# A change to a kernel

A Trainium2 kernel in raw Bass. Each change is traced through the code before it is run; then its result is given, and at the end why.

## The inputs

From the reference program:

~~~python
kernel_name = 'mk_perceiver_d1_seqx_r2_b5b8dc'
~~~

The reference program's inputs, by name, type and shape:

~~~text
x: float32 [2, 128, 2048]
ctx_4096: float32 [2, 2048, 2048]
L0_xattn_x1_scale: float32 [1]
L0_xattn_x1_zp: float32 [1]
L0_xattn_x2_scale: float32 [1]
L0_xattn_x2_zp: float32 [1]
L0_attn_Wq: float32 [2048, 2048]
L0_attn_Wkv: float32 [2048, 128]
L0_attn_Wo: float32 [2048, 2048]
L0_ffn_qweight: int32 [256, 2048]
L0_ffn_qzeros: int32 [16, 256]
L0_ffn_scales: float32 [16, 2048]
L0_ffn_bias: float32 [2048]
~~~

## The kernel

This version passes the check below. Parts that the changes do not touch are left out, as marked.

~~~python
import numpy as np
import concourse.bass as bass
from concourse import mybir
from contextlib import ExitStack
F32 = mybir.dt.float32
F32R = mybir.dt.float32r
BF16 = mybir.dt.bfloat16
U8 = mybir.dt.uint8
U16 = mybir.dt.uint16
I32 = mybir.dt.int32
ALU = mybir.AluOpType
ACT = mybir.ActivationFunctionType
AXX = mybir.AxisListType.X
P = 128
B = 2
D = 2048
KT = D // P
CH = 512
NCH = D // CH
HEADS = 32
DH = D // HEADS
GRP = 4
PAIRS = KT // GRP
UNITS = B * GRP
EPS = 1e-5
QSHIFT = 128.0
MASKED = -3.0e38
RING = 4
CTX_RING = 2 * RING
Q8 = 8
BITS = 4
GROUPSIZE = 128
QROWS = D * BITS // 32
HALVES = QROWS // P
PACK = 32 // BITS
PER_GROUP = GROUPSIZE // PACK
CTX_TILES = B * KT
GROUPS = D // GROUPSIZE
NPAIR = KT // 2
CBLK = 32
W_Q, W_O, W_F, W_END = 0, 16, 32, 48
USED = list(range(W_O + 3)) + [W_O + 4, W_O + 3] + list(range(W_O + 5, W_END))
def slot_of(w):
    return w % RING if w < W_O else (w - W_O) % (RING + 1)
def before_in_slot(w):
    if w < W_O + RING:
        return w - RING
    return W_O - 1 if w == W_O + RING else w - RING - 1
def slopes():
    start = 2.0 ** (-2.0 ** (-(np.log2(HEADS) - 3)))
    return [float(np.float32(start ** (i + 1))) for i in range(HEADS)]
def perceiver(nc, x, ctx_in, s1, z1, s2, z2, wq, wkv, wo, qweight, qzeros, scales, bias, out):
    ctx_pairs = ctx_in.rearrange("b (t p e) n -> (b t) p e n", p=P, e=2)
# ... lines 54 to 56 left out
    with ExitStack() as ec:
        def sb(name, shape, dt):
            return ec.enter_context(nc.sbuf_tensor(name, shape, dt))
        def sem(name):
            return ec.enter_context(nc.semaphore(name))
        resid = sb("resid", [P, B, D], F32)
        work = sb("work", [P, B, D], F32)
        with nc.sbuf_tensor("nib_pad", [P, D], F32), nc.sbuf_tensor("nib_a", [P, D], F32) as nib_a, \
                nc.sbuf_tensor("raw_fifth", [P, D], F32) as raw_fifth, \
                nc.sbuf_tensor("corr_r", [P, D], F32R) as corr_r:
            pass
        with nc.sbuf_tensor("corr_pad", [P, 3, D], F32), nc.sbuf_tensor("corr_rows", [P, D], F32) as corr_rows:
# ... lines 69 to 71 left out
        with nc.sbuf_tensor("ctx_more", [P, RING, D], F32) as ctx_more:
            pass
        w_hi = sb("w_hi", [P, RING, D], F32R)
        with nc.sbuf_tensor("raw", [P, RING, D], F32) as raw:
            pass
        w_lo = sb("w_lo", [P, RING, D], F32R)
        scale = sb("scale", [P, HALVES, D], F32)
        with nc.sbuf_tensor("a16", [P, B, D], BF16) as a16, nc.sbuf_tensor("a8", [P, B, D], U8) as a8:
            pass
        with nc.sbuf_tensor("kv_pad", [P, D], F32), nc.sbuf_tensor("kv_raw", [P, D], F32) as kv_raw, \
                nc.sbuf_tensor("at", [P, KT, B * P], BF16) as at, nc.sbuf_tensor("q16", [P, 2, D], BF16) as q16:
            pass
        hd = sb("hd", [P, 2, KT, B * P], F32R)
        hd_hi, hd_lo = hd[:, 0], hd[:, 1]
        with nc.sbuf_tensor("q8", [P, Q8, D], U8) as q8:
            pass
        with nc.sbuf_tensor("packed", [P, HALVES, D], I32) as packed:
            pass
        qt = sb("qt", [P, B, CH], F32)
        prob_t = sb("prob_t", [P, 2, 2 * CH], F32)
        k_rep = sb("k_rep", [P, B, 2, P], F32)
        v_rep = sb("v_rep", [P, B, 4, DH], F32)
        with nc.sbuf_tensor("sel", [P, NCH, P], F32R) as sel, nc.sbuf_tensor("colsum_hi", [P, CH], F32R) as colsum_hi, \
                nc.sbuf_tensor("colsum", [P, CH], F32R) as colsum:
# ... lines 96 to 133 left out
        dif_lo = sb("dif_lo", [P, 1], F32)
        kq = work[:, 0, 0:CH]
        kq_mask = work[:, 0, CH:2 * CH]
        prob_slots = [work[:, 1, 0:D // 2], work[:, 1, D // 2:D], work[:, 0, D // 2:D]]
        corr = corr_rows[:]
        corr_z = nib_a[:]
        corr_up = work[:, 0].bitcast(F32R)
        nib_slots = [nib_a[:], packed[:, 1], work[:, 0]] + [(nib_a[:], work[:, 1], work[:, 0])[m % 3]
                                                           for m in range(3, NPAIR)]
        zraw = kv_t[:].bitcast(I32)
        rsum_t = sums_hi[:]
        kv_hi_t = hd_hi.rearrange("p k m -> p (k m)")[:, 0:D]
        kv_lo_t = hd_hi.rearrange("p k m -> p (k m)")[:, D:2 * D]
        hi_slots = [w_hi[:, s] for s in range(RING)] + [xt_hi.rearrange("p k m -> p (k m)")[:, 0:D]]
        lo_slots = [w_lo[:, s] for s in range(RING)] + [xt_lo.rearrange("p k m -> p (k m)")[:, 0:D]]
        raw_slots = [raw[:, s] for s in range(RING)] + [raw_fifth[:]]
        ctx_slots = [raw[:, s] for s in range(RING)] + [ctx_more[:, s] for s in range(RING)]
        ctx_pair_slots = [t[:, s:s + 2] for t in (raw, ctx_more) for s in (0, 2)]
        bank = ec.enter_context(nc.psum_tensor("bank", [P, 8, CH], F32))
        x_loaded = [sem(f"x_loaded{b}") for b in range(B)]
        prm_loaded = sem("prm_loaded")
        prm_spread = sem("prm_spread")
        wkv_loaded = sem("wkv_loaded")
        ctx_loaded = [sem(f"ctx_loaded{s}") for s in range(CTX_RING // 2)]
        ctx_last = [sem(f"ctx_last{e}") for e in range(2)]
        w_loaded = [sem(f"w_loaded{s}") for s in range(RING + 1)]
        packed_loaded = [sem(f"packed_loaded{h}") for h in range(HALVES)]
        scales_loaded = [sem(f"scales_loaded{h}") for h in range(HALVES)]
        corr_loaded = sem("corr_loaded")
        bias_loaded = sem("bias_loaded")
        k_dup = sem("k_dup")
        v_dup = sem("v_dup")
        stored = sem("stored")
        idents_set = sem("idents_set")
        eps_set = sem("eps_set")
        pool_step = sem("pool_step")
        kq_set = sem("kq_set")
        dve_step = sem("dve_step")
        prm_set = sem("prm_set")
        var_set = sem("var_set")
        sd_set = sem("sd_set")
        a16_set = sem("a16_set")
        norm1 = sem("norm1")
        a8_set = sem("a8_set")
        at_done = sem("at_done")
        at_set = sem("at_set")
        ctx_q = sem("ctx_q")
        ctx_c = sem("ctx_c")
        ctx_mm = sem("ctx_mm")
        sel_rows = sem("sel_rows")
        sel_set = sem("sel_set")
        colsum_out = sem("colsum_out")
        ctx_done = sem("ctx_done")
        resid1 = sem("resid1")
        norm_set = sem("norm_set")
        tr_done = sem("tr_done")
        hi_out = sem("hi_out")
        lo_out = sem("lo_out")
        w_hi_set = sem("w_hi_set")
        w_lo_set = sem("w_lo_set")
        w_lo_pool = sem("w_lo_pool")
        f_hi_set = sem("f_hi_set")
        f_lo_set = sem("f_lo_set")
        kv_hi_set = sem("kv_hi_set")
        kv_lo_set = sem("kv_lo_set")
        w_used = sem("w_used")
        q_done = sem("q_done")
        kv_done = sem("kv_done")
        kv_out = sem("kv_out")
        vt_done = sem("vt_done")
        v_out = sem("v_out")
        qt_set = sem("qt_set")
        score_done = sem("score_done")
        score_out = sem("score_out")
        mx_set = sem("mx_set")
        exp_done = sem("exp_done")
        prob_set = sem("prob_set")
        prob_t_set = sem("prob_t_set")
        av_done = sem("av_done")
        masks_set = sem("masks_set")
        corr_zero = sem("corr_zero")
        corr_set = sem("corr_set")
        corr_hi = sem("corr_hi")
        corr_split = sem("corr_split")
        nib_set = sem("nib_set")
        scale_hi_set = sem("scale_hi_set")
        scale_set = sem("scale_set")
        d8_set = sem("d8_set")
        rs_sum = sem("rs_sum")
        rs_rows = sem("rs_rows")
        rs_done = sem("rs_done")
        rs_set = sem("rs_set")
        rs_out = sem("rs_out")
        o_done = sem("o_done")
        resid2 = sem("resid2")
        ffn_done = sem("ffn_done")
        final_set = sem("final_set")
        block = ec.enter_context(nc.Block())
        sl = slopes()
        COLSUM_BANK = (4, 3)
        CTX_ORDER = ((3, 0, 1, 2), (0, 1, 2, 3))
        AT_BANK = 6
        Q_BANK = ((0, 1), (2, 3), (0, 1), (2, 3))
        KV_BANK = 7
        BLOCK_BANK = 4
        BLK = 32
        O_BANK = ((0, 1), (2, 3), (0, 1), (6, 7))
        def heads_at(b):
            return bank[:, BLOCK_BANK:BLOCK_BANK + 4, (2 + b) * P:(3 + b) * P]
        def tr_bank(n, g):
            if n == 0:
                return g % 3
            return (1, 2, 3, 5)[g] if n == 1 else 4 * (n % B) + g
        def nibble_values(m, e):
            return nib_slots[m].bitcast(BF16).rearrange("p (n e) -> p n e", e=2)[:, :, e]
        def arrivals(w):
            return 16 * sum(slot_of(v) == slot_of(w) for v in range(w + 1))
        def sum_copies(b):
            return group_sum[:, b, CBLK:3 * CBLK].rearrange("p (k c) -> p k c", k=2)[:, :, 0:GROUPS]
        def sums_twice(b):
            return group_sum[:, b, 0:GROUPS].unsqueeze(1).to_broadcast([P, 2, GROUPS])
        def slot_free(engine, w):
            if w >= RING:
                engine.wait_ge(w_used, USED.index(before_in_slot(w)) + 1)
        def attention_over(engine):
            engine.wait_ge(lo_out, 4 * B + UNITS)
        @block.sync
        def _(sp):
            sp.dma_start(resid[:, 0, :], x[0]).then_inc(x_loaded[0], 16)
            for i in range(CTX_TILES // 2 - 1):
                s = i % len(ctx_pair_slots)
                if i == 3:
                    sp.dma_start(resid[:, 1, :], x[1]).then_inc(x_loaded[1], 16)
                if 2 * i >= CTX_RING:
                    sp.wait_ge(ctx_q, 2 * i - CTX_RING + 2)
                sp.dma_start(ctx_pair_slots[s], ctx_pairs[i]).then_inc(ctx_loaded[s], 16)
            for e in range(2):
                i = CTX_TILES - 2 + e
                sp.wait_ge(ctx_q, i - CTX_RING + 1)
                sp.dma_start(ctx_slots[i % CTX_RING], ctx_pairs[i // 2, :, e]).then_inc(ctx_last[e], 16)
            def load_granule(rows, base, w):
                slot_free(sp, w)
                n, kq = divmod(w - base, 4)
                sp.dma_start(raw_slots[slot_of(w)].rearrange("p (t n) -> p t n", t=4),
                             rows[:, 4 * kq:4 * kq + 4, n * CH:(n + 1) * CH]).then_inc(w_loaded[slot_of(w)], 16)
            for w in range(W_Q, W_O):
                if w < RING:
                    sp.wait_ge(ctx_q, CTX_TILES - CTX_RING + w + 1)
                if w == RING:
                    sp.wait_ge(a16_set, 2)
                    sp.dma_start(kv_raw[:].rearrange("p (t n) -> p t n", t=KT), wkv_rows).then_inc(wkv_loaded, 16)
                load_granule(wq_rows, W_Q, w)
                if w in (9, 13):
                    h = (w - 9) // 4
                    for i in range(GROUPS // HALVES):
                        g = h * (GROUPS // HALVES) + i
                        sp.dma_start(scale[i * PER_GROUP:(i + 1) * PER_GROUP, h, :],
                                     scales[g:g + 1, :].to_broadcast([PER_GROUP, D])).then_inc(scales_loaded[h], 16)
            for w in range(W_O, W_O + 12):
                load_granule(wo_rows, W_O, USED[w])
                if w == W_O + RING:
                    sp.wait_ge(corr_zero, 1)
                    for blk in range(3):
                        r = slice(CBLK * blk, CBLK * blk + GROUPS)
                        sp.dma_start(zraw[r, :], qzeros).then_inc(corr_loaded, 16)
                        sp.dma_start(corr[r, :], scales).then_inc(corr_loaded, 16)
            sp.wait_ge(corr_set, 1)
            for blk in range(2):
                sp.dma_start(corr[CBLK * blk + GROUPS:CBLK * blk + GROUPS + 1, :],
                             bias.unsqueeze(0)).then_inc(bias_loaded, 16)
            for w in range(W_O + 12, W_O + 14):
                load_granule(wo_rows, W_O, w)
            attention_over(sp)
            sp.dma_start(packed[:, 0, :], qweight[0:P, :]).then_inc(packed_loaded[0], 16)
            load_granule(wo_rows, W_O, W_O + 14)
            load_granule(wo_rows, W_O, W_O + 15)
            sp.wait_ge(f_lo_set, 4)
            sp.dma_start(packed[:, 1, :], qweight[P:2 * P, :]).then_inc(packed_loaded[1], 16)
            for b in range(B):
                for n in range(NCH):
                    c = slice(n * CH, (n + 1) * CH)
                    sp.wait_ge(final_set, NCH * b + n + 1)
                    sp.dma_start(out[b, :, c], resid[:, b, c]).then_inc(stored, 16)
            sp.wait_ge(stored, 16 * B * NCH)
        @block.gpsimd
        def _(pool):
            steps = [0]
            def link(ins):
                steps[0] += 1
                ins.then_inc(pool_step, 1)
                pool.wait_ge(pool_step, steps[0])
            nc.gpsimd.memset(one_cols[:], 1.0).then_inc(idents_set, 1)
            nc.gpsimd.memset(eps_col[:], EPS / 4).then_inc(eps_set, 1)
            link(nc.gpsimd.memset(ident16[:], 0.0))
            nc.gpsimd.affine_select(out=ident16[:], in_=ident16[:], compare_op=ALU.not_equal, fill=1.0, base=0,
                                    pattern=[[-1, P]], channel_multiplier=1).then_inc(idents_set, 1)
            nc.gpsimd.memset(ones16[:], 1.0).then_inc(idents_set, 1)
            link(nc.gpsimd.memset(ident[:], 0.0))
            nc.gpsimd.affine_select(out=ident[:], in_=ident[:], compare_op=ALU.not_equal, fill=1.0, base=0,
                                    pattern=[[-1, P]], channel_multiplier=1).then_inc(idents_set, 1)
            nc.gpsimd.iota(row_no[:], pattern=[[0, 1]], base=0, channel_multiplier=1).then_inc(sel_rows, 1)
            link(nc.gpsimd.memset(sel_at[:], 0.0))
            for part in range(2):
                for half in range(2):
                    link(nc.gpsimd.affine_select(out=sel_at[:, part], in_=sel_at[:, part], compare_op=ALU.not_equal,
                                                 fill=1.0, base=-(part + 16 * half), pattern=[[-P // NCH, NCH]],
                                                 channel_multiplier=1))
            nc.gpsimd.memset(sel_col[:], 0.0).then_inc(sel_rows, 1)
            pool.wait_ge(sel_rows, 2)
            for g in range(GRP):
                for r in range(4):
                    for e in range(2):
                        link(nc.gpsimd.memset(slope[BLK * r:BLK * r + BLK, g, e:e + 1], -sl[8 * g + 2 * r + e]))
            link(nc.gpsimd.memset(kv_scale[:], 1.0))
            link(nc.gpsimd.memset(kv_scale[0:DH, :], -DH ** -0.5))
            link(nc.gpsimd.memset(group_sum[:], 0.0))
            for blk in range(2):
                link(nc.gpsimd.memset(group_sum[:, :, CBLK * blk + GROUPS:CBLK * blk + GROUPS + 1], 1.0))
# ... lines 352 to 355 left out
            for w in range(2):
                pool.wait_ge(w_hi_set, w + 1)
                nc.gpsimd.tensor_tensor(lo_slots[w], raw_slots[w], hi_slots[w].bitcast(F32),
                                        ALU.subtract).then_inc(w_lo_pool, 1)
            pool.wait_ge(tr_done, 8)
# ... lines 361 to 363 left out
            for r in range(1, 4):
                rows = slice(BLK * r, BLK * r + BLK)
                link(nc.gpsimd.tensor_scalar(kq[rows], kq[rows], 1.0, float(BLK * r), ALU.mult, ALU.add))
            link(nc.gpsimd.tensor_scalar(kq_mask, kq, 0.0, MASKED, ALU.is_gt, ALU.mult))
            nc.gpsimd.tensor_tensor(kq, kq, kq_mask, ALU.add).then_inc(kq_set, 1)
# ... lines 369 to 373 left out
        def _(act):
            def sqrt_of(n):
                b = n % B
                act.wait_ge(var_set, n + 1)
                nc.scalar.activation(sd2[:, b:b + 1], mv[:, b, 1:2], ACT.Sqrt, bias=eps_col[:],
                                     scale=0.25).then_inc(sd_set, 1)
            def round_ctx(i):
                if i < CTX_TILES - 2:
                    act.wait_ge(ctx_loaded[i // 2 % len(ctx_pair_slots)], 16 * (i // CTX_RING + 1))
                else:
                    act.wait_ge(ctx_last[i % 2], 16)
                if i >= Q8:
                    act.wait_ge(ctx_c, i - Q8 + 1)
                nc.scalar.activation(q8[:, i % Q8], ctx_slots[i % CTX_RING], ACT.Identity, bias=prm[:, 3:4],
                                     scale=inv[:, 2:3]).then_inc(ctx_q, 1)
            def quantise_rows(b):
                act.wait_ge(norm1, b + 1)
                nc.scalar.activation(a8[:, b], work[:, b, :], ACT.Identity, bias=prm[:, 1:2],
                                     scale=inv[:, 0:1]).then_inc(a8_set, 1)
            def upper(n, g):
                b = n % B
                to = xt_hi if n < B else hd_hi
                act.wait_ge(tr_done, 4 * n + g + 1)
                nc.scalar.activation(to[:, 4 * g:4 * g + 4, b * P:(b + 1) * P],
                                     bank[:, tr_bank(n, g), :].rearrange("p (t m) -> p t m", t=4),
                                     ACT.Copy).then_inc(hi_out, 1)
            def upper_w(i):
                w = USED[i]
                s = slot_of(w)
                act.wait_ge(w_loaded[s], arrivals(w))
                if w < RING:
                    act.wait_ge(ctx_q, CTX_TILES - RING + w + 1)
                nc.scalar.activation(hi_slots[s], raw_slots[s], ACT.Copy).then_inc(w_hi_set, 1)
            def upper_scales(h):
                act.wait_ge(scales_loaded[h], 16 * (GROUPS // HALVES))
                nc.scalar.activation(scale_hi[:, h], scale[:, h], ACT.Copy).then_inc(scale_hi_set, 1)
            def exps(u):
                act.wait_ge(mx_set, u + 1)
                prob = prob_slots[u % 3]
                for h in range(2 * PAIRS):
                    c = slice(h * P, (h + 1) * P)
                    ins = nc.scalar.activation(prob[:, c], prob[:, c], ACT.Exp, scale=-1.0,
                                               bias=neg_mx[:, u % 2, h:h + 1], accum_out=den[:, u % 2, h:h + 1])
                ins.then_inc(exp_done, 1)
            def heads_hi(u):
                g, b = divmod(u, B)
                act.wait_ge(av_done, u + 1)
                nc.scalar.activation(hd_hi[:, 4 * g:4 * g + 4, b * P:(b + 1) * P], heads_at(b),
                                     ACT.Copy).then_inc(hi_out, 1)
            for i, p in enumerate((s1, z1, s2, z2)):
# ... lines 424 to 483 left out
            def less_eight(m):
                act.wait_ge(nib_set, m + 1)
                values = nib_slots[m]
                nc.scalar.activation(values.bitcast(BF16), values.bitcast(U16), ACT.Copy,
                                     bias=-8.0).then_inc(d8_set, 1)
# ... lines 489 to 495 left out
            def group_sums(b, groups):
                for g in groups:
                    rows = work[:, b, g * GROUPSIZE:(g + 1) * GROUPSIZE]
                    ins = nc.scalar.activation(rows, rows, ACT.Copy, accum_out=group_sum[:, b, g:g + 1])
                if g == GROUPS - 1:
                    ins.then_inc(rs_sum, 1)
                    act.wait_ge(rs_sum, b + 1)
                    nc.scalar.activation(sum_copies(b), sums_twice(b), ACT.Copy).then_inc(rs_rows, 1)
# ... lines 504 to 519 left out
        def _(dve):
            steps = [0]
            def link(ins):
                steps[0] += 1
                ins.then_inc(dve_step, 1)
                dve.wait_ge(dve_step, steps[0])
            def moments(b, ins):
                link(ins)
                nc.vector.bn_aggr(mv[:, b, :], stats[:, b].rearrange("p c s -> p (c s)")).then_inc(var_set, 1)
            def stats_of(b, n):
                return nc.vector.bn_stats(stats[:, b, n, :], resid[:, b, n * CH:(n + 1) * CH])
            def reciprocal_sd(n):
                b = n % B
                dve.wait_ge(var_set, n + 1)
                nc.vector.tensor_scalar(var4[:, b:b + 1], mv[:, b, 1:2], 0.25, EPS / 4, ALU.mult, ALU.add)
                dve.wait_ge(sd_set, n + 1)
                link(nc.vector.reciprocal(nt[:, 0:1], sd2[:, b:b + 1]))
                link(nc.vector.scalar_tensor_tensor(out=nt[:, 1:2], in0=nt[:, 0:1], scalar=var4[:, b:b + 1],
                                                    in1=sd2[:, b:b + 1], op0=ALU.mult, op1=ALU.add))
                link(nc.vector.reciprocal(rstd[:, b:b + 1], nt[:, 1:2]))
            def normalise(b):
                return nc.vector.tensor_scalar(work[:, b, :], resid[:, b, :], mv[:, b, 0:1], rstd[:, b:b + 1],
                                               ALU.subtract, ALU.mult)
            def remainder(n, g):
                b = n % B
                hi, lo = (xt_hi, xt_lo) if n < B else (hd_hi, hd_lo)
                dve.wait_ge(hi_out, 4 * n + g + 1 + (0 if n < B else UNITS))
                nc.vector.tensor_tensor(lo[:, 4 * g:4 * g + 4, b * P:(b + 1) * P],
                                        bank[:, tr_bank(n, g), :].rearrange("p (t m) -> p t m", t=4),
                                        hi[:, 4 * g:4 * g + 4, b * P:(b + 1) * P].bitcast(F32),
                                        ALU.subtract).then_inc(lo_out, 1)
            def remainder_w(i):
                s = slot_of(USED[i])
                dve.wait_ge(w_hi_set, i + 1)
                nc.vector.tensor_tensor(lo_slots[s], raw_slots[s], hi_slots[s].bitcast(F32),
                                        ALU.subtract).then_inc(w_lo_set, 1)
            dve.wait_ge(prm_spread, 1)
# ... lines 557 to 561 left out
            def selector():
                dve.wait_ge(sel_rows, 2)
                link(nc.vector.tensor_scalar(row_no[:], row_no[:], 16, None, ALU.bitwise_and))
                nc.vector.tensor_scalar(lower_row[:], row_no[:], -1.0 / 16, None, ALU.mult)
                link(nc.vector.tensor_copy(dif_hi[:], dif[:, 1:2]))
                link(nc.vector.tensor_tensor(dif_lo[:], dif[:, 1:2], dif_hi[:].bitcast(F32), ALU.subtract))
                link(nc.vector.tensor_scalar(sel_col[:], sel_at[:, 1], dif_lo[:], None, ALU.mult))
                link(nc.vector.scalar_tensor_tensor(out=sel_col[:], in0=sel_at[:, 0], scalar=dif_hi[:].bitcast(F32),
                                                    in1=sel_col[:], op0=ALU.mult, op1=ALU.add))
                for n in range(NCH):
                    ins = nc.vector.tensor_scalar(sel[:, n, :], ones16[:], sel_col[:, n:n + 1], None, ALU.mult)
                ins.then_inc(sel_set, 1)
            def first_moments(b):
                dve.wait_ge(x_loaded[b], 16)
                for n in range(NCH):
                    ins = stats_of(b, n)
                moments(b, ins)
            def normalise_first(b):
                reciprocal_sd(b)
                normalise(b).then_inc(norm1, 1)
            def shift_first(b):
                dve.wait_ge(a8_set, b + 1)
                nc.vector.tensor_scalar(a16[:, b, :], a8[:, b, :], -QSHIFT, None, ALU.add, ALU.add,
                                        accum_out=rowsum[:, b:b + 1]).then_inc(a16_set, 1)
                dve.wait_ge(a16_set, b + 1)
            def add_row_term(b):
                link(nc.vector.tensor_scalar(rowterm[:, b:b + 1], rowsum[:, b:b + 1], dif[:, 3:4], kdd[:],
                                             ALU.mult, ALU.add))
                link(nc.vector.tensor_scalar(rowterm[:, b:b + 1], rowterm[:, b:b + 1], ss[:], None, ALU.mult))
                link(nc.vector.tensor_scalar(resid[:, b, :], resid[:, b, :], rowterm[:, b:b + 1], None, ALU.add))
            def first_t_out(b):
                dve.wait_ge(at_done, b + 1)
                for h in range(2):
                    nc.vector.tensor_copy(at[:, 8 * h:8 * h + 8, b * P:(b + 1) * P],
                                          bank[:, AT_BANK + h, :].bitcast(BF16).rearrange("p (t m) -> p t m", t=8)
                                          ).then_inc(at_set, 1)
            def convert_ctx(i):
                dve.wait_ge(ctx_q, i + 1)
                if i >= 2:
                    dve.wait_ge(ctx_mm, i - 1)
                nc.vector.tensor_scalar(q16[:, i % 2], q8[:, i % Q8], -QSHIFT, None, ALU.add).then_inc(ctx_c, 1)
            def colsums(b):
                dve.wait_ge(ctx_mm, KT * (b + 1))
                link(nc.vector.tensor_copy(colsum_hi[:], bank[:, COLSUM_BANK[b], :]))
                nc.vector.scalar_tensor_tensor(out=colsum[:], in0=colsum_hi[:].bitcast(F32), scalar=lower_row[:],
                                               in1=bank[:, COLSUM_BANK[b], :], op0=ALU.mult,
                                               op1=ALU.add).then_inc(colsum_out, 1)
            def first_residual(b, n):
                c = slice(n * CH, (n + 1) * CH)
                dve.wait_ge(ctx_done, NCH * b + CTX_ORDER[b].index(n) + 1)
                nc.vector.scalar_tensor_tensor(out=resid[:, b, c], in0=bank[:, 4 * b + n, :], scalar=ss[:],
                                               in1=resid[:, b, c], op0=ALU.mult, op1=ALU.add).then_inc(resid1, 1)
            def first_stats(b, n):
                dve.wait_ge(resid1, NCH * b + CTX_ORDER[b].index(n) + 1)
                return stats_of(b, n)
            first_moments(0)
            normalise_first(0)
# ... lines 619 to 673 left out
            def q_blocks(u):
                n, b = divmod(u, B)
                if b == 0:
                    dve.wait_ge(q_done, n + 1)
                else:
                    dve.wait_ge(w_used, USED.index(W_Q + 4 * n + 3) + 1)
                if u >= 2:
                    dve.wait_ge(score_done, u - 1)
                nc.vector.transpose(qt[:, u % 2, :].rearrange("p (m r q) -> p r m q", m=4, r=4),
                                    bank[:, Q_BANK[n][b], :].rearrange("p (r m d) -> p r m d", r=4, m=4)
                                    ).then_inc(qt_set, 1)
# ... lines 685 to 694 left out
            def lower_scales(h):
                dve.wait_ge(scale_hi_set, h + 1)
                nc.vector.tensor_tensor(scale[:, h], scale[:, h], scale_hi[:, h], ALU.subtract).then_inc(scale_set, 1)
            def biased_scores(u):
# ... lines 699 to 704 left out
                for e in range(2):
                    ins = nc.vector.scalar_tensor_tensor(out=prob[:, e * CH:(e + 1) * CH].rearrange("p (i k) -> p i k", i=4),
                                                         in0=kq.rearrange("p (i k) -> p i k", i=4),
                                                         scalar=slope[:, u // B, e:e + 1],
# ... lines 709 to 711 left out
            def maxima(u):
                dve.wait_ge(score_out, u + 1)
                nc.vector.tensor_reduce(neg_mx[:, u % 2, :], prob_slots[u % 3].rearrange("p (h k) -> p h k", k=P), AXX,
                                        ALU.min).then_inc(mx_set, 1)
            def over_sum(u):
                dve.wait_ge(exp_done, u + 1)
                link(nc.vector.reciprocal(rden[:, u % 2, :], den[:, u % 2, :]))
                heads = prob_slots[u % 3].rearrange("p (h k) -> p h k", k=P)
                nc.vector.tensor_tensor(heads, heads, rden[:, u % 2, :].unsqueeze(2).to_broadcast([P, 2 * PAIRS, P]),
                                        ALU.mult).then_inc(prob_set, 1)
            def prob_blocks(u):
                dve.wait_ge(prob_set, u + 1)
                if u >= 2:
                    dve.wait_ge(av_done, u - 1)
                nc.vector.transpose(prob_t[:, u % 2, :], prob_slots[u % 3]).then_inc(prob_t_set, 1)
            def heads_lo(u):
                g, b = divmod(u, B)
                dve.wait_ge(hi_out, 4 * B + u + 1)
                nc.vector.tensor_tensor(hd_lo[:, 4 * g:4 * g + 4, b * P:(b + 1) * P],
                                        heads_at(b), hd_hi[:, 4 * g:4 * g + 4, b * P:(b + 1) * P].bitcast(F32),
                                        ALU.subtract).then_inc(lo_out, 1)
            for n in range(1, NCH + 1):
# ... lines 734 to 754 left out
            def second_residual(n, b):
                c = slice(n * CH, (n + 1) * CH)
                if b == 0:
                    dve.wait_ge(o_done, n + 1)
                else:
                    dve.wait_ge(w_used, USED.index(W_O + 4 * n + 3) + 1)
                nc.vector.tensor_tensor(resid[:, b, c], bank[:, O_BANK[n][b], :], resid[:, b, c],
                                        ALU.add).then_inc(resid2, 1)
                dve.wait_ge(resid2, B * n + b + 1)
                return stats_of(b, n)
            def nibbles(m):
                h, s = divmod(m, 4)
                dve.wait_ge(packed_loaded[h], 16)
                if m in (2, 4):
                    dve.wait_ge(tr_done, 4 * (m // 2 + 2))
                    dve.wait_ge(rs_sum, m // 2)
                elif m >= 3:
                    dve.wait_ge(f_lo_set, 2 * (m - 3) + 2)
                nc.vector.tensor_scalar(nib_slots[m].bitcast(I32), packed[:, h, :], BITS * s, 0x000F000F,
                                        ALU.logical_shift_right, ALU.bitwise_and).then_inc(nib_set, 1)
            def ffn_upper(j):
                m, e = divmod(j, 2)
                dve.wait_ge(d8_set, m + 1)
                slot_free(dve, W_F + j)
                nc.vector.tensor_tensor(hi_slots[slot_of(W_F + j)], nibble_values(m, e), scale_hi[:, m // 4, :],
                                        ALU.mult).then_inc(f_hi_set, 1)
            def ffn_lower(j):
                m, e = divmod(j, 2)
                nc.vector.tensor_tensor(lo_slots[slot_of(W_F + j)], nibble_values(m, e), scale[:, m // 4, :],
                                        ALU.mult).then_inc(f_lo_set, 1)
            second_residual(0, 0)
            remainder_w(W_O + 6)
            second_residual(0, 1)
            remainder_w(W_O + 7)
            dve.wait_ge(corr_loaded, 16 * 6)
            rows = slice(0, 3 * CBLK)
            zi = corr_z[rows, :].bitcast(I32)
            for j in range(PACK):
                ins = nc.vector.tensor_scalar(zi.rearrange("p (n j) -> p n j", j=PACK)[:, :, j], zraw[rows, :],
                                              BITS * j, 15, ALU.logical_shift_right, ALU.bitwise_and)
            link(ins)
            remainder_w(W_O + 8)
            link(nc.vector.tensor_scalar(corr_z[rows, :], zi, -1.0, 7.0, ALU.mult, ALU.add))
            remainder_w(W_O + 9)
            nc.vector.tensor_tensor(corr[rows, :], corr[rows, :], corr_z[rows, :], ALU.mult).then_inc(corr_set, 1)
            remainder_w(W_O + 10)
            second_residual(1, 0)
# ... lines 802 to 832 left out
            for j in range(3, KT):
# ... lines 834 to 841 left out
                ffn_lower(j)
                if j % 2 == 0 and 3 <= j // 2 + 1 < NPAIR:
                    nibbles(j // 2 + 1)
            for b in range(B):
                for n in range(NCH):
                    c = slice(n * CH, (n + 1) * CH)
                    dve.wait_ge(ffn_done, NCH * b + n + 1)
                    nc.vector.tensor_tensor(resid[:, b, c], bank[:, 4 * b + n, :], resid[:, b, c],
                                            ALU.add).then_inc(final_set, 1)
        @block.tensor
        def _(pe):
            mm = nc.tensor.matmul
            def first_transposes(b):
                pe.wait_ge(a16_set, b + 1)
                for k in range(KT):
                    ins = nc.tensor.transpose(bank[:, AT_BANK + k // 8, :].bitcast(BF16)[:, (k % 8) * P:(k % 8 + 1) * P],
                                              a16[:, b].rearrange("m (t p e) -> m t e p", p=P, e=2)[:, k // 2, k % 2],
                                              ident16[:])
                ins.then_inc(at_done, 1)
            def ctx_tile(b, k):
# ... lines 862 to 864 left out
                for n in range(NCH):
                    mm(bank[:, 4 * b + n, :], at[:, k, b * P:(b + 1) * P], q16[:, i % 2, n * CH:(n + 1) * CH],
                       start=start, stop=False)
                if start and b == 1:
                    pe.wait_ge(resid1, 1)
                for n in range(NCH):
                    r = P // NCH * n
                    ins = mm(bank[r:r + P // NCH, COLSUM_BANK[b], :], ones16[:, 0:P // NCH],
                             q16[:, i % 2, n * CH:(n + 1) * CH], start=start, stop=stop)
                ins.then_inc(ctx_mm, 1)
            def zero_point(b):
                pe.wait_ge(colsum_out, b + 1)
                for n in CTX_ORDER[b]:
                    mm(bank[:, 4 * b + n, :], sel[:, n, :], colsum[:], start=False,
                       stop=True).then_inc(ctx_done, 1)
            def transposes(n, tiles=range(KT)):
                b = n % B
                pe.wait_ge(norm_set, n + 1)
                for t in tiles:
                    g = t // 4
                    if n < B:
                        rows = work[:, b, :].rearrange("m (p t) -> m t p", t=KT)[:, t, :]
                    else:
                        h, r = divmod(t, PACK)
                        j = r // 2 + 4 * (r % 2)
                        rows = work[:, b, :].rearrange("m (h p j) -> m h j p", h=HALVES, j=PACK)[:, h, j, :]
                    if n == 0 and t == 12:
                        pe.wait_ge(lo_out, 1)
                    if n == 1 and t == 0:
                        pe.wait_ge(colsum_out, B)
                    ins = nc.tensor.transpose(bank[:, tr_bank(n, g), (t % 4) * P:(t % 4 + 1) * P], rows, ident[:])
                    if t % 4 == 3:
                        ins.then_inc(tr_done, 1)
            def three_products(out_bank, x_hi, x_lo, w, c, first, last):
                hi, lo = hi_slots[slot_of(w)], lo_slots[slot_of(w)]
                mm(bank[:, out_bank, :], x_hi, hi[:, c], start=first, stop=False)
                mm(bank[:, out_bank, :], x_hi, lo[:, c], start=False, stop=False)
                return mm(bank[:, out_bank, :], x_lo, hi[:, c], start=False, stop=last)
            def q_by_upper(w, b):
                pe.wait_ge(w_hi_set, w + 1)
                pe.wait_ge(lo_out, 4 * (b + 1))
                if b == 1:
                    pe.wait_ge(resid1, B * NCH)
                for x_part in (xt_hi, xt_lo):
                    for t in range(4):
                        k = 4 * (w - W_Q) + t
                        mm(bank[:, Q_BANK[0][b], :], x_part[:, k, b * P:(b + 1) * P],
                           hi_slots[slot_of(w)][:, t * CH:(t + 1) * CH], start=k == 0 and x_part is xt_hi, stop=False)
            def q_by_lower(w, b):
                if w < 2:
                    pe.wait_ge(w_lo_pool, w + 1)
                else:
                    pe.wait_ge(w_lo_set, w - 1)
                for t in range(4):
                    k = 4 * (w - W_Q) + t
                    ins = mm(bank[:, Q_BANK[0][b], :], xt_hi[:, k, b * P:(b + 1) * P],
                             lo_slots[slot_of(w)][:, t * CH:(t + 1) * CH], start=False, stop=k == KT - 1)
                if b == B - 1:
                    ins.then_inc(w_used, 1)
                elif k == KT - 1:
                    ins.then_inc(q_done, 1)
            def q_granule(w, b):
                n, kq = divmod(w - W_Q, 4)
                pe.wait_ge(w_lo_set, w - 1)
                if kq == 0 and n >= 2:
                    pe.wait_ge(qt_set, B * (n - 2) + b + 1)
                for t in range(4):
                    k, m = 4 * kq + t, slice(b * P, (b + 1) * P)
                    ins = three_products(Q_BANK[n][b], xt_hi[:, k, m], xt_lo[:, k, m], w, slice(t * CH, (t + 1) * CH),
                                         k == 0, k == KT - 1)
                if b == B - 1:
                    ins.then_inc(w_used, 1)
                elif kq == 3:
                    ins.then_inc(q_done, 1)
            def keys_values():
                pe.wait_ge(kv_lo_set, 1)
                pe.wait_ge(lo_out, 8)
                pe.wait_ge(resid1, B * NCH)
                for k in range(KT):
                    c = slice(k * P, (k + 1) * P)
                    if k > 0:
                        mm(bank[:, KV_BANK, 0:B * P], kv_lo_t[:, c], xt_hi[:, k, :], start=False, stop=False)
                    ins = mm(bank[:, KV_BANK, :], kv_hi_t[:, c], xt[:, :, k, :], start=k == 0, stop=k == KT - 1)
                    if k == 0:
                        mm(bank[:, KV_BANK, 0:B * P], kv_lo_t[:, c], xt_hi[:, k, :], start=False, stop=False)
                ins.then_inc(kv_done, 1)
            def value_rows():
                pe.wait_ge(kv_out, 1)
                for b in range(B):
                    ins = nc.tensor.transpose(bank[:, KV_BANK, B * P + b * DH:B * P + (b + 1) * DH],
                                              kv_t[DH:P, b * P:(b + 1) * P], ident[DH:P, DH:P])
                ins.then_inc(vt_done, 1)
            def scores(u):
                b = u % B
                heads = qt[:, u % B, :].rearrange("p (e c m) -> p e c m", e=2, c=2)
                pe.wait_ge(qt_set, u + 1)
                if u == 0:
                    pe.wait_ge(v_out, 1)
                    pe.wait_ge(k_dup, 8 * 16)
                else:
                    pe.wait_ge(score_out, u)
                if b == 0 and u > 0:
                    pe.wait_ge(lo_out, 4 * B + u)
                for e in range(2):
                    for c in range(2):
                        for i in range(4):
                            rows = slice(BLK * i, BLK * i + BLK)
                            ins = mm(bank[:, BLOCK_BANK + i, e * P:(e + 1) * P], heads[rows, e, c],
                                     k_rep[rows, b, c, :], start=c == 0, stop=c == 1)
                ins.then_inc(score_done, 1)
            def attend(u):
                b = u % B
                probs = prob_t[:, u % 2, :].rearrange("p (e i j q) -> p e j i q", e=2, i=4, j=4)
                pe.wait_ge(prob_t_set, u + 1)
                if u == 0:
                    pe.wait_ge(v_dup, 16 * 16)
                if b == 0:
                    pe.wait_ge(score_out, u + 2)
                else:
                    pe.wait_ge(lo_out, 4 * B + u)
                for j in range(4):
                    for e in range(2):
                        for r in range(4):
                            rows = slice(BLK * r, BLK * r + BLK)
                            ins = mm(bank[e * DH:(e + 1) * DH, BLOCK_BANK + r, (2 + b) * P:(3 + b) * P],
                                     v_rep[rows, b, j, :], probs[rows, e, j], start=j == 0, stop=j == 3)
                ins.then_inc(av_done, 1)
            def o_granule(i, b):
                n, kq = divmod(i, 4)
                w = W_O + i
                pe.wait_ge(w_lo_set, USED.index(w) - 1)
                if n == 0:
                    pe.wait_ge(lo_out, 4 * B + B * kq + b + 1)
                    if kq == 0:
                        pe.wait_ge(qt_set, B * (NCH - 2) + b + 1)
                elif kq == 0 and n == 1:
                    pe.wait_ge(qt_set, B * (NCH - 1) + b + 1)
                elif kq == 0:
                    pe.wait_ge(lo_out, 4 * B + UNITS)
                    pe.wait_ge(resid2, B * (n - 2) + b + 1)
                for t in range(4):
                    k, m = 4 * kq + t, slice(b * P, (b + 1) * P)
                    ins = three_products(O_BANK[n][b], hd_hi[:, k, m], hd_lo[:, k, m], w, slice(t * CH, (t + 1) * CH),
                                         k == 0, k == KT - 1)
                if b == B - 1:
                    ins.then_inc(w_used, 1)
                elif kq == 3:
                    ins.then_inc(o_done, 1)
            def sums_transposed():
                pe.wait_ge(rs_rows, B)
                pe.wait_ge(lo_out, 4 * B + UNITS + 8)
                for b in range(B):
                    ins = nc.tensor.transpose(bank[:, 7, b * P:(b + 1) * P], group_sum[:, b, :], ident[:])
                ins.then_inc(rs_done, 1)
            def f_part(j, b, n, part):
                left, right = ((hd_hi, hi_slots), (hd_lo, hi_slots), (hd_hi, lo_slots))[part]
                return mm(bank[:, 4 * b + n, :], left[:, j, b * P:(b + 1) * P],
                          right[slot_of(W_F + j)][:, n * CH:(n + 1) * CH],
                          start=part == 0 and j == 0, stop=part == 2 and j == KT - 1)
            def f_by_upper(j, b, chunks=range(NCH)):
                pe.wait_ge(f_hi_set, j + 1)
                pe.wait_ge(lo_out, 4 * B + UNITS + 4 * (b + 1))
                for part in range(2):
                    for n in chunks:
                        f_part(j, b, n, part)
            def f_by_lower(j, b, chunks=range(NCH)):
                pe.wait_ge(f_lo_set, j + 1)
                for n in chunks:
                    ins = f_part(j, b, n, 2)
                if b == B - 1 and n == NCH - 1:
                    ins.then_inc(w_used, 1)
            def f_granule(j, b, chunks=range(NCH)):
                f_by_upper(j, b, chunks)
                f_by_lower(j, b, chunks)
            def f_last_granule(b):
                pe.wait_ge(f_lo_set, KT)
                for n in range(NCH):
                    for part in range(3):
                        ins = f_part(KT - 1, b, n, part)
                    ins.then_inc(ffn_done, 1)
            def correction():
                for b in range(B):
                    for n in range(NCH):
                        mm(bank[:, 4 * b + n, :], rsum[:, b * P:(b + 1) * P], corr_r[:, n * CH:(n + 1) * CH],
                           start=False, stop=False)
            pe.wait_ge(idents_set, 1)
            pe.wait_ge(prm_loaded, 16 * 4)
            mm(bank[:, 5, 0:4], one_cols[:], prm_row[:], start=True, stop=True).then_inc(prm_spread, 1)
            pe.wait_ge(idents_set, 4)
            first_transposes(0)
            pe.wait_ge(at_set, 2)
            for k in range(KT):
                if k == KT - 2:
                    first_transposes(1)
                ctx_tile(0, k)
            pe.wait_ge(sel_set, 1)
            zero_point(0)
            pe.wait_ge(at_set, 2 * B)
            for k in range(KT):
                if k == 4:
                    transposes(0, range(12))
                if k == 5:
                    transposes(0, range(12, KT))
                ctx_tile(1, k)
            q_by_upper(0, 0)
            zero_point(1)
            q_by_upper(1, 0)
            q_by_lower(0, 0)
            q_by_upper(2, 0)
            q_by_upper(3, 0)
            transposes(1)
            q_by_lower(1, 0)
            for w in range(2):
                q_by_upper(w, 1)
                q_by_lower(w, 1)
            q_by_upper(2, 1)
            q_by_lower(2, 0)
            q_by_lower(2, 1)
            q_by_upper(3, 1)
            q_by_lower(3, 0)
            keys_values()
            q_by_lower(3, 1)
            value_rows()
            for n in range(1, NCH):
                ua, ub = 2 * n - 2, 2 * n - 1
                w = W_Q + 4 * n
                q_granule(w, 0)
                if n >= 2:
                    scores(ua)
                q_granule(w, 1)
                if n == 1:
                    scores(ua)
                q_granule(w + 1, 0)
                scores(ub)
                q_granule(w + 1, 1)
                q_granule(w + 2, 0)
                q_granule(w + 2, 1)
                attend(ua)
                q_granule(w + 3, 0)
                attend(ub)
                q_granule(w + 3, 1)
            o_granule(0, 0)
            scores(6)
            o_granule(0, 1)
            o_granule(1, 0)
            scores(7)
            o_granule(1, 1)
            o_granule(2, 0)
            o_granule(2, 1)
            attend(6)
            o_granule(4, 0)
            attend(7)
            o_granule(4, 1)
            o_granule(3, 0)
            o_granule(5, 0)
            o_granule(3, 1)
            o_granule(5, 1)
            for i in range(6, 12):
                o_granule(i, 0)
                o_granule(i, 1)
            for i in range(12, 16):
                o_granule(i, 0)
            o_granule(12, 1)
            o_granule(13, 1)
            transposes(2)
            o_granule(14, 1)
            o_granule(15, 1)
            f_granule(0, 0)
            f_granule(1, 0)
            transposes(3)
            f_by_upper(2, 0)
            f_granule(0, 1, range(NCH - 1))
            f_by_lower(2, 0)
            f_granule(1, 1, range(NCH - 1))
            sums_transposed()
            f_granule(2, 1, range(NCH - 1))
            pe.wait_ge(rs_out, 1)
            for j in range(3):
                f_granule(j, 1, range(NCH - 1, NCH))
            pe.wait_ge(corr_split, 1)
            correction()
            for j in range(3, KT - 2):
                f_granule(j, 0)
                f_granule(j, 1)
            for b in range(B):
                f_granule(KT - 2, b)
                f_last_granule(b)
_INS = ['x', 'ctx_4096', 'L0_xattn_x1_scale', 'L0_xattn_x1_zp', 'L0_xattn_x2_scale', 'L0_xattn_x2_zp',
        'L0_attn_Wq', 'L0_attn_Wkv', 'L0_attn_Wo', 'L0_ffn_qweight', 'L0_ffn_qzeros', 'L0_ffn_scales', 'L0_ffn_bias']
def kernel(**inputs):
    import numpy as _np
    import concourse.bacc as _bacc
    from concourse import mybir as _mybir
    from concourse.bass_utils import run_bass_kernel_spmd as _run
    nc = _bacc.Bacc("TRN2", target_bir_lowering=False, num_devices=1)
    arrays, args = {}, []
    for name in _INS:
        a = _np.ascontiguousarray(inputs[name])
        arrays[f"in_{name}"] = a
        args.append(nc.dram_tensor(f"in_{name}", a.shape, _mybir.dt.from_np(a.dtype), kind="ExternalInput").ap())
    args.append(nc.dram_tensor("out_x", (B, P, D), _mybir.dt.float32, kind="ExternalOutput").ap())
    perceiver(nc, *args)
    r = _run(nc, [arrays], core_ids=[0])
    return r.results[0]["out_x"]
~~~

## The check

Each version is built for the chip and then run in the instruction-level simulator with its race detector on. The run must end, and the outputs must be finite and agree with the reference within bounds. A version can fail by a data race, a semaphore race, a deadlock, NaN or inf, wrong values, a read of memory that it has not written, or a refusal by the build. The simulator fills memory that was never written with NaN and refuses most reads of bytes that still belong to an earlier tile.

## Change 1, to the kernel above

~~~diff
--- before.py
+++ after.py
@@ -1021,17 +1021,34 @@
                 return mm(bank[:, 4 * b + n, :], left[:, j, b * P:(b + 1) * P],
                           right[slot_of(W_F + j)][:, n * CH:(n + 1) * CH],
                           start=part == 0 and j == 0, stop=part == 2 and j == KT - 1)
+            def f_halves(j, b, parts, last=False):
+                for part in parts:
+                    left, right = ((hd_hi, hi_slots), (hd_lo, hi_slots), (hd_hi, lo_slots))[part]
+                    for n in range(NCH):
+                        for a in range(2):
+                            c = (n + 2 * a) % NCH
+                            rows = slice(a * P // 2, (a + 1) * P // 2)
+                            ins = mm(bank[:, 4 * b + c, :], left[rows, j, b * P:(b + 1) * P],
+                                     right[slot_of(W_F + j)][rows, c * CH:(c + 1) * CH],
+                                     start=part == 0 and j == 0 and n < 2, stop=False)
+                return ins
             def f_by_upper(j, b, chunks=range(NCH)):
                 pe.wait_ge(f_hi_set, j + 1)
                 pe.wait_ge(lo_out, 4 * B + UNITS + 4 * (b + 1))
+                if len(chunks) == NCH:
+                    f_halves(j, b, range(2))
+                    return
                 for part in range(2):
                     for n in chunks:
                         f_part(j, b, n, part)
             def f_by_lower(j, b, chunks=range(NCH)):
                 pe.wait_ge(f_lo_set, j + 1)
-                for n in chunks:
-                    ins = f_part(j, b, n, 2)
-                if b == B - 1 and n == NCH - 1:
+                if len(chunks) == NCH:
+                    ins = f_halves(j, b, range(2, 3))
+                else:
+                    for n in chunks:
+                        ins = f_part(j, b, n, 2)
+                if b == B - 1 and chunks[-1] == NCH - 1:
                     ins.then_inc(w_used, 1)
             def f_granule(j, b, chunks=range(NCH)):
                 f_by_upper(j, b, chunks)
~~~

### Trace

1. The hunk, in order.
- New `f_halves`: splits each K=128 product into partitions 0-63 and 64-127. It reads `hd_hi`/`hd_lo` and a hi or lo weight slot, and writes banks 4b..4b+3.
- `f_by_upper`: with four chunks it calls `f_halves(j, b, range(2))` and returns. Its two waits stay in front.
- `f_by_lower`: with four chunks it calls `f_halves(j, b, range(2, 3))`. The `w_used` test becomes `chunks[-1] == NCH - 1`.
- No buffer, pool or semaphore is added.

2. Which calls take the new path? `f_granule(0, 0)`, `f_granule(1, 0)`, `f_by_upper(2, 0)` and `f_by_lower(2, 0)` do, as do both batches for j = 3..13 and `f_granule(KT - 2, b)` with j = 14. The calls with `range(NCH - 1)` have length 3 and `range(NCH - 1, NCH)` has length 1, so b = 1, j = 0..2 keeps `f_part`. `f_last_granule` calls `f_part` directly for j = 15.

3. Indices by hand, `c = (n + 2 * a) % NCH`, b = 0.
- n=0: a=0 gives c=0, rows 0-63; a=1 gives c=2, rows 64-127.
- n=1: c=1 lower rows, c=3 upper rows.
- n=2: c=2 lower, c=0 upper.
- n=3: c=3 lower, c=1 upper.
Every chunk gets both halves exactly once per part, so the sum over 128 partitions is whole. The three parts pair hd_hi with hi, hd_lo with hi, and hd_hi with lo, as before.

4. Does each bank get one `start`, first? The flag is `part == 0 and j == 0 and n < 2`. The four instructions with n < 2 go to banks 0, 2, 1 and 3, each bank's first. The n = 2, 3 halves have start False and add on bits already set. M=128 covers all four quadrants, so every bit of the bank is handled. For b = 1, j = 0 still starts through `f_part`: banks 4, 5, 6 in the first call and 7 in the later one. At j = 3 the new path never starts. This closes.

5. Does `stop=False` everywhere leave a group unended? The last contribution is j = 15, part 2 in `f_part`, with `stop=part == 2 and j == KT - 1`. `f_last_granule` issues it for every n, with `ffn_done` behind it. The old code also had no stop before j = 15. Closed.

6. Count of `w_used`. Before, b = 1 incremented when the last n was 3. Now `chunks[-1]` is 3 for `range(4)` and for `range(3, 4)`, and 2 for `range(3)`. So j = 0..2 increment once each in the one-chunk loop, and j = 3..14 once each. The total is unchanged, and `slot_free(dve, W_F + j)` sees the same values.

7. Does that increment cover all reads? It rides on n=3, a=1, the upper half; n=3, a=0 on the lower half precedes it. The Trainium skill's TensorE page states that matmuls on different tiles start and complete in program order, and that one increment on the last tile is sound. `scores` and `attend` already use it. The slot is therefore not rewritten early, and `f_hi_set` and `f_lo_set` waits precede both parts.

8. Are the operands legal? `left[rows, j, ...]` is F32R, 64 partitions from 0 or 64, with M=128. `right[...][rows, ...]` has the same start partition and N=512, one bank. Both starts are multiples of 32, so they select row groups 0-1 and 2-3. The output starts at partition 0. `hi_slots[4]` is the `xt_hi` view, sliced on partitions the same way. All bytes were written over 128 partitions by `ffn_upper`/`ffn_lower`, `upper` and the transposed remainders. No space changes.

9. Now PSUM. Rows 0-63 and 64-127 are two row tiles. Positions in one part:
- 0: low, bank 0
- 1: high, bank 2
- 2: low, bank 1
- 3: high, bank 3
- 4: low, bank 2
- 5: high, bank 0
- 6: low, bank 3
- 7: high, bank 1
The next part begins at position 8: low, bank 0.
Bank 2 is written by the high tile at 1 and by the low tile at 4. Bank 0 is written low at 0, high at 5, low at 8. Bank 3 has 3 and 6; bank 1 has 2, 7 and 10. Within one `f_halves` call no wait separates any of these pairs.

10. Does the queue order them? The Trainium skill's PSUM page says that different row tiles cannot access one bank at the same time, that the ISA does not restrict it, and that software must synchronise them. Two such writes in one bank and quadrant were measured to raise PSUM_COLLISION. All 128 output partitions are shared here, so every quadrant is common to both tiles.

11. Argument on the other side: neighbours 0 and 1 use banks 0 and 2, so the overlapping pair is apart. Position 4 shares its tile with 2, and 2 completes no earlier than 1. With equal N=512 streams the timing keeps 1 and 4 from overlapping by about one whole matmul. The rotation by two banks relies on this spacing. It is a timing and completion-order argument, with no semaphore behind it.

12. How does the printed code treat the same hazard elsewhere? `scores` sends row tile i to `bank[:, BLOCK_BANK + i, ...]`, and `attend` sends row tile r to `BLOCK_BANK + r`: one bank per row tile. `value_rows` uses rows 64-127 in bank 7 behind `kv_out`, and `scores` then waits `v_out`. Row tiles never alternate on a bank without a wait. The new function is the first printed place where they do.

13. Borders with full-height matmuls: `correction` and `f_last_granule` use all row groups, sharing groups with both halves, so they follow rather than run beside them. The bodies of `ctx_tile`, `transposes` and `biased_scores` are partly left out; nothing found depends on them.

14. Weighing. Arithmetic, start flags, counts and slots all hold, and numbers should agree if the run completes. The one open fault is cross-row-tile writes to one bank without a semaphore, first at `f_granule(0, 0)`, bank 2, positions 1 and 4. A detector that demands ordering between row tiles would report it there on every schedule. One that only compares simulated intervals would probably let the spaced pairs through. The rule that queue order does not serve across row tiles makes the race somewhat the likelier forecast.

Verdict before the run: it fails with a data race (chance of passing: 42 in 100).

### Result

The version failed with a data race.

~~~text
PsumBankConflict: PSUM bank conflict (core 0): PE WRITE(bank) and the earlier PE WRITE(bank) both use PSUM bank 2, partitions 0-31, and nothing orders them: the earlier instruction is PE instruction #1533 and engine PE is only synchronized with PE instructions through #1507. PSUM collision: two Tensor Engine matmuls from different row tiles (stationary operands at SBUF partitions 64 and 0, tiling mode 64x128) write the same PSUM bank quadrant (partitions 0-127 and 0-127) without ordering. The PE array runs different row tiles of one tiling mode concurrently; on trn2 this is NRT error 1004 (PSUM_COLLISION) at 4 or more fp32 columns per matmul and silently wrong sums at 1-2 columns.
Prior Instruction I-3129 :  PE Matmult out=[dt.float32@bank_set+1024:[[4096, 128], [1, 512]]] in=[dt.float32r@w_hi_set+527360:[[8192, 64], [1, 512]], dt.float32r@hd_set+524288:[[8192, 64], [1, 128]]] start_tensor_calc=True stop_tensor_calc=False tile_size=(64, 128) tile_position=(64, 0) 
Current Instruction I-3132 :  PE Matmult out=[dt.float32@bank_set+1024:[[4096, 128], [1, 512]]] in=[dt.float32r@w_hi_set+3072:[[8192, 64], [1, 512]], dt.float32r@hd_set:[[8192, 64], [1, 128]]] start_tensor_calc=False stop_tensor_calc=False tile_size=(64, 128) tile_position=(0, 0) 
~~~

## Trying a fix

Steps 9, 10 and 14 found this fault: I-3129 is position 1, the upper rows (tile 64) into bank 2, and I-3132 is position 4, the lower rows (tile 0) into bank 2. PE instruction #1533 is the earlier one, with synchronization reaching only #1507.

~~~diff
--- before.py
+++ after.py
@@ -229,4 +229,5 @@
         ffn_done = sem("ffn_done")
         final_set = sem("final_set")
+        half_step = sem("half_step")
         block = ec.enter_context(nc.Block())
         sl = slopes()
@@ -1022,8 +1023,11 @@
                           right[slot_of(W_F + j)][:, n * CH:(n + 1) * CH],
                           start=part == 0 and j == 0, stop=part == 2 and j == KT - 1)
+            half_steps = [0]
             def f_halves(j, b, parts, last=False):
                 for part in parts:
                     left, right = ((hd_hi, hi_slots), (hd_lo, hi_slots), (hd_hi, lo_slots))[part]
                     for n in range(NCH):
+                        if half_steps[0] > 1:
+                            pe.wait_ge(half_step, half_steps[0] - 1)
                         for a in range(2):
                             c = (n + 2 * a) % NCH
@@ -1032,4 +1036,7 @@
                                      right[slot_of(W_F + j)][rows, c * CH:(c + 1) * CH],
                                      start=part == 0 and j == 0 and n < 2, stop=False)
+                        if not (last and n == NCH - 1):
+                            ins.then_inc(half_step, 1)
+                            half_steps[0] += 1
                 return ins
             def f_by_upper(j, b, chunks=range(NCH)):
@@ -1045,5 +1052,5 @@
                 pe.wait_ge(f_lo_set, j + 1)
                 if len(chunks) == NCH:
-                    ins = f_halves(j, b, range(2, 3))
+                    ins = f_halves(j, b, range(2, 3), last=b == B - 1)
                 else:
                     for n in chunks:
~~~

Each pair waits for the pair two before it, the nearest that used its banks with the tiles swapped; the pair still in flight uses the other two. The pair carrying w_used skips half_step, and batch 0's pairs cover it before banks 4 to 7 return. Risks: 324 pairs minus 12 give a count of 312, the newest increment is uncounted but later in PE order, and borders with full-height matmuls keep queue order only. Chance of passing: 82 in 100.

The patched version passed the check.

The pass confirms that `half_step` orders the row tiles: it cures the fault. It was not run on a chip. "Each pair waits for the pair two before it" is too wide. The first two pairs wait for nothing, and after a skipped increment the next two wait one pair less; their banks are the other batch's. At j = 14 `f_last_granule(1)` follows the skipped pair with no batch 0 pair between. Overlap beyond neighbouring pairs is given up.

## Why change 1 failed

The rule is in the PSUM page of the Trainium skill: different row tiles may not write one bank and quadrant at once, and software must synchronise them. Before the change `f_part` used all 128 rows, so one row tile wrote each bank and queue order was enough.

The hazard is real on a chip: at 512 columns an overlap gives error 1004. Whether the spacing of these matmuls would let them overlap is not run.

The trace in hindsight. The forecast was right. Steps 9 and 10 decided it. One side remark is false: step 13 lists `transposes` among the bodies partly left out. That body is printed whole; of the three that step 13 names, only `ctx_tile` and `biased_scores` have lines left out, and nothing rested on them. The result settles the doubt of steps 11 and 14: the checker takes neither queue order nor a spacing of three matmuls as ordering between row tiles. Step 7's reliance on one last increment for both halves agrees with the pass: the patched version keeps `w_used` on the last upper half.

To carry over. When a change splits a matmul's contraction into row tiles, list which tile writes each PSUM bank and quadrant in issue order, and require a completion wait or an explicit drain wherever a different row tile of the same tiling mode follows on the same one. Rotating the banks only spaces the writes apart.
